# A change to a kernel

A Trainium2 kernel in Tile. Each change is traced through the code before it is run; then its result is given, and at the end why.

## The kernel

This version passes the check below.

~~~python
import heapq
from contextlib import ExitStack
import numpy as np
import concourse.bass as bass
import concourse.tile as tile
from concourse import bass_utils, mybir
F32 = mybir.dt.float32
F16 = mybir.dt.float16
BF = mybir.dt.bfloat16
I32 = mybir.dt.int32
U32 = mybir.dt.uint32
AF = mybir.ActivationFunctionType
ALU = mybir.AluOpType
AX = mybir.AxisListType
PSUM = bass.MemoryType.PSUM
DRAM = bass.MemoryType.DRAM
P = 128
NB = 8
D = 256
MAGIC = 12599808.0
RND = 12582912.0
OFF = {"q": 0, "k": 256, "v": 512, "g": 1024, "gk": 1536}
WID = {"q": 256, "k": 256, "v": 512, "g": 512, "gk": 16}
CW = 1552
NT = 39
CAP = 2048 + P
NROW = 8 * CAP + P
ROW = 264
WE = 3072
CST = [("idf", P), ("tri", P), ("up", P + 1), ("ltrif", P), ("rev", 8), ("ecap", 8), ("jj", NT), ("cj", NT), ("idsf", 16), ("trash", P)]
NCST = sum(k for _, k in CST)
GROUPS = 1, 2, 2, 2, 1
TAGS_A = {
    "A": (3, "ps_ws ptg py pt pt2 pz pd pq pv_ pg pa pax po pto pyo ph0 ph1 pyf"),
    "C": (2, "xT pq2 psc ptr pk ptc cT pout x2T pl pr pvv"),
    "D": (2, "psk"),
    "E": (1, "po2"),
}
TAGS_B = {
    "T": (1, "pcnt pt3x"),
    "H": (4, "phr ph0 ph1 pyf"),
    "G": (1, "pgr"),
    "Y": (2, "pyr"),
}
class Ctx:
    def psum(self, name, dt=F32):
        tag = self.tag[name]
        return self.ps.tile([P, 512 if dt == F32 else 1024], dt, tag=tag, name="p_" + name, bufs=self.pb[tag])
def bc(ap, shape):
    return ap.to_broadcast(shape)
def rsqrt(K, out, v, scale, eps, tag):
    nc = K.nc
    t = K.sm.tile([P, v.shape[1]], F32, tag="rq" + tag, name="rsq")
    nc.scalar.activation(t, v, AF.Ln, scale=scale, bias=K.eps[eps])
    nc.scalar.activation(out, t, AF.Exp, scale=-0.5)
OPT = {"lnl1": "a", "lnl2": "a", "xq0": "a", "xq1": "a", "xg": "a", "oq": "a", "kx": "a", "aX": "a", "gs": "v", "qhi": "a", "qlo": "v", "xThi": "a", "cThi": "a", "x2hi": "v", "x2T": "v", "quant0": "v", "quant1": "v", "quant2": "p", "quant3": "p", "v2": "v", "cu": "a", "x2lo": "p", "oqn": "p", "thg": "p", "g": "p"}
def affine(K, e, out, x, scale, bias):
    nc = K.nc
    if e == "a":
        f = AF.Copy if isinstance(bias, float) else AF.Identity
        nc.scalar.activation(out, x, f, scale=scale, bias=bias)
    else:
        (nc.vector if e == "v" else nc.gpsimd).tensor_scalar(out, x, scale, bias, ALU.mult, ALU.add)
def evac(K, e, out, x, bias=0.0):
    nc = K.nc
    if e == "a":
        nc.scalar.activation(out, x, AF.Copy, bias=bias) if bias else nc.scalar.copy(out, x)
    elif bias:
        nc.vector.tensor_scalar(out, x, bias, None, ALU.add)
    else:
        nc.vector.tensor_copy(out, x)
def eng(K, e):
    return {"v": K.nc.vector, "p": K.nc.gpsimd}[e]
def consts(K, A):
    nc, cp = K.nc, K.cp
    c = cp.tile([P, NCST], F32, name="cst")
    nc.scalar.dma_start(c, A["cst"])
    o = 0
    for n, k in CST:
        setattr(K, n, c[:, o : o + k])
        o += k
    K.idh = cp.tile([P, P], F16, name="idh")
    nc.vector.tensor_copy(K.idh, K.idf)
    K.ones = cp.tile([P, P], F32, name="ones")
    nc.gpsimd.memset(K.ones, 1.0)
    ep = cp.tile([P, 2], F32, name="ep")
    K.eps = {}
    for i, v in enumerate((1e-8, 1e-5)):
        nc.gpsimd.memset(ep[:, i : i + 1], v)
        K.eps[v] = ep[:, i : i + 1]
def s1_weights(K, A):
    nc = K.nc
    wp = K.s1w
    K.tern = wp.tile([P, 2, CW], F16, name="tern")
    K.two = wp.tile([P, 4, D], F16, name="two")
    K.tgk2 = wp.tile([16, D], F16, name="tgk2")
    K.n5 = wp.tile([P, 5, D], F32, name="n5")
    nc.scalar.dma_start(K.n5, A["n5"].partition_broadcast(P))
    lp = K.ld
    wall = lp.tile([P, 2, CW], F32, name="wall")
    nc.sync.dma_start(wall, A["wall"].rearrange("(k p) o -> p k o", p=P))
    wo = lp.tile([P, 4, D], F32, name="wo")
    nc.sync.dma_start(wo, A["wo"].rearrange("(k p) o -> p k o", p=P))
    wgk2 = lp.tile([16, D], F32, name="wgk2")
    nc.sync.dma_start(wgk2, A["wgk2"])
    K.ngk2 = wp.tile([P, 16], F32, name="ngk2")
    nc.sync.dma_start(K.ngk2, A["ngk2"].partition_broadcast(P))
    K.bgk2 = wp.tile([P, D], F32, name="bgk2")
    nc.sync.dma_start(K.bgk2, A["bgk2"].partition_broadcast(P))
    K.xb[1] = load_x(K, A, 1)
    K.no = wp.tile([P, 2 * D], F32, name="no")
    nc.sync.dma_start(K.no, A["no"].partition_broadcast(P))
    wsc = K.cp.tile([P, 7], F32, name="wsc")
    asum = lp.tile([P, 7], F32, name="asum")
    nc.gpsimd.memset(asum, 0.0)
    icnt = lp.tile([P, 7], F32, name="icnt")
    names = ["q", "k", "v", "g", "gk"]
    cnt = [65536, 65536, 131072, 131072, 4096, 4096, 131072]
    for i in range(7):
        nc.gpsimd.memset(icnt[:, i : i + 1], 1.0 / cnt[i])
    junk = lp.tile([P, 1024], BF, name="junk")
    for i, n in enumerate(names):
        w = WID[n]
        v = wall[:, :, OFF[n] : OFF[n] + w]
        if i in (2, 4):
            nc.vector.tensor_reduce(asum[:, i : i + 1], v, AX.XY, ALU.add, apply_absolute_value=True)
        else:
            nc.scalar.activation(junk[:, : 2 * w].rearrange("p (k o) -> p k o", k=2), v, AF.Abs, accum_out=asum[:, i : i + 1])
    nc.vector.tensor_reduce(asum[:16, 5:6], wgk2, AX.X, ALU.add, apply_absolute_value=True)
    nc.scalar.activation(junk.rearrange("p (k o) -> p k o", k=4), wo, AF.Abs, accum_out=asum[:, 6:7])
    ps = K.psum("ps_ws")
    nc.tensor.matmul(ps[:, :7], K.ones, asum, start=True, stop=True)
    nc.vector.tensor_tensor(wsc, ps[:, :7], icnt, ALU.mult)
    nc.vector.tensor_scalar(wsc, wsc, 1e-5, None, ALU.max)
    wr = lp.tile([P, 7], F32, name="wr")
    nc.vector.reciprocal(wr, wsc)
    K.cw = K.cp.tile([P, 7], F32, name="cw")
    nc.vector.tensor_scalar(K.cw, wsc, 512.0 / 127.0, None, ALU.mult)
    def ternary(out, src, sc, en):
        en.tensor_scalar(src, src, sc, RND, ALU.mult, ALU.add)
        nc.vector.tensor_scalar(out, src, -RND, -1.0, ALU.add, ALU.max)
        nc.vector.tensor_scalar(out, out, 1.0, None, ALU.min)
    for i in (4, 0, 1, 2, 3):
        n = names[i]
        w = WID[n]
        ternary(K.tern[:, :, OFF[n] : OFF[n] + w], wall[:, :, OFF[n] : OFF[n] + w], wr[:, i : i + 1],
                nc.vector if i in (4, 0, 1) else nc.gpsimd)
    ternary(K.tgk2, wgk2, wr[:16, 5:6], nc.vector)
    ternary(K.two, wo, wr[:, 6:7], nc.gpsimd)
def act_scales(K, am, rstd, tag):
    nc = K.nc
    _, n, m = am.shape
    mm = K.sm.tile([P, n, m], F32, tag=tag + "mm", name="mm")
    rb = bc(rstd.unsqueeze(2), [P, n, m])
    nc.vector.tensor_tensor(mm, am, rb, ALU.mult)
    nc.vector.tensor_scalar(mm, mm, 1e-5, None, ALU.max)
    s = K.sm.tile([P, n, m], F32, tag=tag + "s", name="s")
    nc.vector.reciprocal(s, mm)
    nc.vector.scalar_tensor_tensor(s, s, 127.0, rb, ALU.mult, ALU.mult)
    return s, mm
def layernorm(K, pre, out, tag):
    nc = K.nc
    st = K.sm.tile([P, 2, 6], F32, tag="lnst" + tag, name="lnst")
    mv = K.sm.tile([P, 2, 2], F32, tag="lnmv" + tag, name="lnmv")
    for c in range(2):
        nc.vector.bn_stats(st[:, c, :], pre[:, c, :])
        nc.vector.bn_aggr(mv[:, c, :], st[:, c, :])
    r = K.sm.tile([P, 2], F32, tag="lnr" + tag, name="lnr")
    rsqrt(K, r, mv[:, :, 1], 1.0, 1e-5, tag)
    nb = K.sm.tile([P, 2], F32, tag="lnb" + tag, name="lnb")
    nc.vector.scalar_tensor_tensor(nb, mv[:, :, 0], -1.0, r, ALU.mult, ALU.mult)
    for c in range(2):
        affine(K, OPT["ln" + tag], out[:, c, :], pre[:, c, :], r[:, c : c + 1], nb[:, c : c + 1])
def load_x(K, A, b):
    xb = K.s1.tile([P, 2, D], F32, tag="xb", name="xb", bufs=K.bf["xb"])
    K.nc.sync.dma_start(xb, A["x"][b * 256 : (b + 1) * 256, :].rearrange("(c p) d -> p c d", p=P))
    return xb
def stage1(K, A, b):
    nc, w, sm = K.nc, K.s1, K.sm
    xb = K.xb.pop(b) if b in K.xb else load_x(K, A, b)
    us = []
    am = sm.tile([P, 2, 5], F32, tag="am", name="am")
    ssq = sm.tile([P, 2], F32, tag="ssq", name="ssq")
    for c in range(2):
        junk = w.tile([P, D], BF, tag="junk", name="junk", bufs=1)
        nc.scalar.activation(junk, xb[:, c, :], AF.Square, accum_out=ssq[:, c : c + 1])
        u = w.tile([P, 5, D], F32, tag="u", name="u", bufs=K.bf["u"])
        nc.gpsimd.tensor_tensor(u, bc(xb[:, c : c + 1, :], [P, 5, D]), K.n5, ALU.mult)
        nc.vector.tensor_reduce(am[:, c, :], u, AX.X, ALU.max, apply_absolute_value=True)
        us.append(u)
    yield 9
    rstd = sm.tile([P, 2], F32, tag="rstd", name="rstd")
    rsqrt(K, rstd, ssq, 1.0 / D, 1e-8, "a")
    s, mm = act_scales(K, am, rstd, "m")
    dq = sm.tile([P, 2, 5], F32, tag="dq", name="dq", bufs=4)
    nc.vector.tensor_tensor(dq, mm, bc(K.cw[:, None, :5], [P, 2, 5]), ALU.mult)
    def quant(i, en, pt, o):
        for c in range(2):
            u = us[c][:, i, :]
            en.tensor_scalar(u, u, s[:, c, i : i + 1], MAGIC, ALU.mult, ALU.add)
            vh = u.bitcast(F16)[:, ::2]
            for k in range(2):
                nc.tensor.transpose(pt[:, o + k * 256 + c * P : o + k * 256 + (c + 1) * P], vh[:, k * P : (k + 1) * P], K.idh)
    pt = K.psum("ptg", F16)
    quant(4, nc.vector, pt, 0)
    xg = w.tile([P, 2, 256], F16, tag="xg", name="xg", bufs=1)
    evac(K, OPT["xg"], xg.rearrange("p k t -> p (k t)"), pt[:, :512], -3.0)
    yield 12
    py = K.psum("py")
    for c in range(2):
        for k in range(2):
            nc.tensor.matmul(py[:, c * 16 : c * 16 + 16], xg[:, k, c * P : (c + 1) * P], K.tern[:, k, OFF["gk"] :],
                             start=(k == 0), stop=(k == 1))
    S2 = [P, 2, 16]
    y1 = sm.tile(S2, F32, tag="y1", name="y1")
    nc.vector.tensor_tensor(y1, py[:, :32].rearrange("p (c r) -> p c r", c=2), bc(dq[:, :, 4:5], S2), ALU.mult)
    sq = sm.tile(S2, F32, tag="ysq", name="ysq")
    nc.vector.tensor_tensor(sq, y1, y1, ALU.mult)
    ms2 = sm.tile([P, 2], F32, tag="ms2", name="ms2")
    nc.vector.tensor_reduce(ms2, sq, AX.X, ALU.add)
    rs2 = sm.tile([P, 2], F32, tag="rs2", name="rs2")
    rsqrt(K, rs2, ms2, 1.0 / 16, 1e-8, "b")
    u2 = sm.tile(S2, F32, tag="yu2", name="yu2")
    nc.vector.tensor_tensor(u2, y1, bc(K.ngk2[:, None, :], S2), ALU.mult)
    am2 = sm.tile([P, 2, 1], F32, tag="pam2", name="pam2")
    nc.vector.tensor_reduce(am2, u2, AX.X, ALU.max, apply_absolute_value=True)
    s2, mm2 = act_scales(K, am2, rs2, "p2")
    dq2 = sm.tile([P, 2], F32, tag="pdq2", name="pdq2")
    nc.vector.tensor_scalar(dq2, mm2[:, :, 0], K.cw[:, 5:6], None, ALU.mult)
    nc.vector.tensor_tensor(u2, u2, bc(s2, S2), ALU.mult)
    nc.vector.tensor_scalar(u2, u2, MAGIC, None, ALU.add)
    yield 14
    skv = sm.tile([P, 2], F32, tag="skv", name="skv", bufs=4)
    nc.vector.tensor_tensor(skv, dq[:, :, 1], dq[:, :, 2], ALU.mult)
    so = sm.tile([P, 2], F32, tag="so", name="so", bufs=4)
    nc.vector.scalar_tensor_tensor(so, dq[:, :, 0], 0.125, dq[:, :, 3], ALU.mult, ALU.mult)
    ng = sm.tile([P, 2], F32, tag="ng", name="ng", bufs=4)
    nc.vector.tensor_scalar(ng, dq[:, :, 3], -1.0, None, ALU.mult)
    xq = w.tile([P, 4, 2, 256], F16, tag="xq", name="xq", bufs=K.bf["xq"])
    for i2 in range(2):
        pt = K.psum("pt", F16)
        quant(2 * i2, eng(K, OPT["quant%d" % (2 * i2)]), pt, 0)
        quant(2 * i2 + 1, eng(K, OPT["quant%d" % (2 * i2 + 1)]), pt, 512)
        evac(K, OPT["xq%d" % i2], xq[:, 2 * i2 : 2 * i2 + 2].rearrange("p a k t -> p (a k t)"), pt, -3.0)
    yield 16
    pt2 = K.psum("pt2", F16)
    for c in range(2):
        nc.tensor.transpose(pt2[:16, c * P : (c + 1) * P], u2[:, c, :].bitcast(F16)[:, ::2], K.idh)
    yq = w.tile([16, 256], F16, tag="yq", name="yq", bufs=1)
    nc.vector.tensor_scalar(yq, pt2[:16, :256], -3.0, None, ALU.add)
    pz = K.psum("pz")
    z = w.tile([P, 2, D], F32, tag="z", name="z", bufs=1)
    for c in range(2):
        nc.tensor.matmul(pz[:, c * D : (c + 1) * D], yq[:, c * P : (c + 1) * P], K.tgk2, start=True, stop=True)
        nc.vector.scalar_tensor_tensor(z[:, c, :], pz[:, c * D : (c + 1) * D], dq2[:, c : c + 1], K.bgk2, ALU.mult, ALU.add)
    e = w.tile([P, 2, D], F32, tag="ge", name="ge", bufs=1)
    nc.scalar.activation(e, z, AF.Abs)
    nc.scalar.activation(e, e, AF.Exp, scale=-1.0)
    nc.scalar.activation(e, e, AF.Ln, bias=1.0)
    nc.scalar.activation(z, z, AF.Relu, scale=-1.0)
    g = w.tile([P, 2, D], F32, tag="g", name="g", bufs=1)
    eng(K, OPT["g"]).tensor_tensor(g, z, e, ALU.add)
    yield 21
    eD = w.tile([P, 2, 257], F32, tag="eD", name="eD", bufs=1)
    eN = w.tile([P, 2, 256], F32, tag="eN", name="eN", bufs=1)
    for d in range(2):
        pd = K.psum("pd")
        nc.tensor.matmul(pd[:, 0:P], g[:, 0, d * P : (d + 1) * P], K.up[:, :P], start=True, stop=True)
        nc.tensor.matmul(pd[:, P : 2 * P + 1], g[:, 1, d * P : (d + 1) * P], K.up, start=True, stop=True)
        nc.scalar.activation(eD[:, d, :], pd[:, :257], AF.Exp)
        nc.scalar.activation(eN[:, d, :], pd[:, :256], AF.Exp, scale=-1.0)
    xf = sm.tile([P, 2], F32, tag="xf", name="xf")
    nc.vector.tensor_tensor(xf, eD[:, :, 127], eD[:, :, 256], ALU.mult)
    qt = w.tile([P, 2, 256], F32, tag="qt", name="qt", bufs=1)
    kt = w.tile([P, 2, 256], F32, tag="kt", name="kt", bufs=1)
    kx = w.tile([P, 2, P], F32, tag="kx", name="kx", bufs=1)
    for n, dst, ex, i in (("q", qt, eD, 0), ("k", kt, eN, 1)):
        pq = K.psum("pq")
        for d in range(2):
            for k in range(2):
                o = OFF[n] + d * P
                nc.tensor.matmul(pq[:, d * 256 : (d + 1) * 256], K.tern[:, k, o : o + P], xq[:, i, k, :], start=(k == 0), stop=(k == 1))
        nc.vector.tensor_tensor(dst, pq.rearrange("p (d t) -> p d t", d=2), ex[:, :, :256], ALU.mult)
    for d in range(2):
        affine(K, OPT["kx"], kx[:, d, :], kt[:, d, :P], xf[:, d : d + 1], 0.0)
    yield 25
    vs = w.tile([P, 2, 512], F32, tag="vs", name="vs", bufs=1)
    gg = []
    for c in range(2):
        pv = K.psum("pv_")
        for k in range(2):
            nc.tensor.matmul(pv, xq[:, 2, k, c * P : (c + 1) * P], K.tern[:, k, OFF["v"] : OFF["v"] + 512], start=(k == 0), stop=(k == 1))
        nc.scalar.activation(vs[:, c, :], pv, AF.Copy, scale=skv[:, c : c + 1])
        pg = K.psum("pg")
        for k in range(2):
            nc.tensor.matmul(pg, xq[:, 3, k, c * P : (c + 1) * P], K.tern[:, k, OFF["g"] : OFF["g"] + 512], start=(k == 0), stop=(k == 1))
        gs = w.tile([P, 512], F32, tag="gs", name="gs", bufs=2)
        evac(K, OPT["gs"], gs, pg)
        th = w.tile([P, 512], F32, tag="th", name="th", bufs=K.bf["th"])
        nc.scalar.activation(th, gs, AF.Exp, scale=ng[:, c : c + 1])
        nc.scalar.activation(th, th, AF.Ln, bias=1.0)
        nc.scalar.activation(th, th, AF.Exp, scale=-1.0)
        eng(K, OPT["thg"]).tensor_tensor(th, th, gs, ALU.mult)
        gg.append(th)
    yield 29
    triB = bc(K.tri[:, None, :], [P, 4, P])
    aD, aX = [], []
    for r in range(2):
        rs_ = slice(r * 64, r * 64 + 64)
        pa = K.psum("pa")
        for j in range(2):
            for c in range(2):
                cs = slice(c * P, (c + 1) * P)
                nc.tensor.matmul(pa[:, (2 * j + c) * P : (2 * j + c + 1) * P], kt[rs_, j, cs], qt[rs_, j, cs], start=True, stop=True)
        a = w.tile([P, 4, P], F32, tag=f"aD{r}", name="aD", bufs=1)
        nc.vector.tensor_tensor(a, pa.rearrange("p (h t) -> p h t", h=4), triB, ALU.mult)
        aD.append(a)
        pa = K.psum("pax")
        for j in range(2):
            nc.tensor.matmul(pa[:, j * P : (j + 1) * P], kx[rs_, j, :], qt[rs_, j, P:], start=True, stop=True)
        a = w.tile([P, 2, P], F32, tag=f"aX{r}", name="aX", bufs=1)
        evac(K, OPT["aX"], a, pa[:, : 2 * P].rearrange("p (h t) -> p h t", h=2))
        aX.append(a)
    yield 33
    am2 = sm.tile([P, 2, 1], F32, tag="am2", name="am2")
    ssq = sm.tile([P, 2], F32, tag="ssq2", name="ssq2")
    for c in range(2):
        po = K.psum("po")
        for h in range(4):
            hs = slice(h * P, (h + 1) * P)
            if c == 0:
                nc.tensor.matmul(po[:, hs], aD[h % 2][:, h // 2 * 2, :], vs[:, 0, hs], start=True, stop=True)
            else:
                nc.tensor.matmul(po[:, hs], aX[h % 2][:, h // 2, :], vs[:, 0, hs], start=True, stop=False)
                nc.tensor.matmul(po[:, hs], aD[h % 2][:, h // 2 * 2 + 1, :], vs[:, 1, hs], start=False, stop=True)
        o2 = gg[c]
        nc.vector.scalar_tensor_tensor(o2, po, so[:, c : c + 1], o2, ALU.mult, ALU.mult)
        junk = w.tile([P, 512], BF, tag="junk2", name="junk2", bufs=1)
        nc.scalar.activation(junk, o2, AF.Square, accum_out=ssq[:, c : c + 1])
        eng(K, OPT["oqn"]).tensor_tensor(o2, o2, K.no, ALU.mult)
        nc.vector.tensor_reduce(am2[:, c, :], o2, AX.X, ALU.max, apply_absolute_value=True)
    yield 40
    rs = sm.tile([P, 2], F32, tag="rs", name="rs")
    rsqrt(K, rs, ssq, 1.0 / 512, 1e-8, "c")
    s2, mm2 = act_scales(K, am2, rs, "o")
    dwo = sm.tile([P, 2], F32, tag="dwo", name="dwo")
    nc.vector.tensor_scalar(dwo, mm2[:, :, 0], K.cw[:, 6:7], None, ALU.mult)
    pt = K.psum("pto", F16)
    for c in range(2):
        v2 = gg[c]
        affine(K, OPT["v2"], v2, v2, s2[:, c, :], MAGIC)
        vh = v2.bitcast(F16)[:, ::2]
        for k in range(4):
            nc.tensor.transpose(pt[:, k * 256 + c * P : k * 256 + (c + 1) * P], vh[:, k * P : (k + 1) * P], K.idh)
    oq = w.tile([P, 4, 256], F16, tag="oq", name="oq", bufs=1)
    evac(K, OPT["oq"], oq.rearrange("p k t -> p (k t)"), pt, -3.0)
    yield 44
    py = K.psum("pyo")
    for c in range(2):
        for k in range(4):
            nc.tensor.matmul(py[:, c * D : (c + 1) * D], oq[:, k, c * P : (c + 1) * P], K.two[:, k, :], start=(k == 0), stop=(k == 3))
        nc.vector.scalar_tensor_tensor(xb[:, c, :], py[:, c * D : (c + 1) * D], dwo[:, c : c + 1], xb[:, c, :], ALU.mult, ALU.add)
    x1 = K.x1p.tile([P, 2, D], F32, tag="x1", name="x1", bufs=K.bf["x1"])
    layernorm(K, xb, x1, "l1")
    K.x1[b] = x1
    yield 49
def s2_prep(K, A):
    nc, cp = K.nc, K.s2c
    K.w4 = cp.tile([P, 2, 2, 4, D], F16, name="w4")
    K.bo = cp.tile([1, 2, D], F16, name="bo")
    K.bq = cp.tile([P, 2], F32, name="bq")
    nc.sync.dma_start(K.bq, A["bq"].rearrange("(c p) -> p c", p=P), allow_slow_non_contiguous=True)
    K.ra = cp.tile([P, 256], F32, name="ra")
    K.khl = K.dp.tile([2, D, NB * 77], F16, name="khl")
    K.vpd = K.dp.tile([NB, 77, 16, 32], F32, name="vpd")
    K.qst = [cp.tile([125, 16, 256], F16, name=f"qst{i}") for i in range(2)]
    K.kst = [cp.tile([125, 16, 77], F16, name=f"kst{i}") for i in range(2)]
    lp = K.ld
    if True:
        split_load(K, K.w4[:, 0].rearrange("p k q o -> p k (q o)"), K.w4[:, 1].rearrange("p k q o -> p k (q o)"), A["w4"].rearrange("(k p) o -> p k o", p=P))
        cx = lp.tile([P, 2, 2, NB * 77], F16, name="cx")
        split_load(K, cx[:, 0], cx[:, 1], A["ctxT"].rearrange("(k p) o -> p k o", p=P))
        yield 5
        bk = lp.tile([P, 2], F32, name="bk")
        nc.sync.dma_start(bk, A["bk"].rearrange("(c p) -> p c", p=P), allow_slow_non_contiguous=True)
        bv = lp.tile([77, D], F32, name="bv")
        nc.sync.dma_start(bv, A["bv"].partition_broadcast(77))
        bo = lp.tile([1, D], F32, name="bof")
        nc.sync.dma_start(bo, A["bo"].unsqueeze(0))
        nc.vector.tensor_copy(K.bo[:, 0], bo)
        nc.vector.tensor_tensor(K.bo[:, 1], bo, K.bo[:, 0], ALU.subtract)
        mi = lp.tile([P, 2, 77], I32, name="mi")
        nc.sync.dma_start(mi, A["mask"].rearrange("(c p) k -> p c k", p=P))
        mf = lp.tile([P, 2, 77], F32, name="mf")
        nc.vector.tensor_copy(mf, mi)
        nc.vector.tensor_scalar(mf, mf, 0.0, None, ALU.not_equal)
        ra = lp.tile([P, 2], F32, name="ra_")
        nc.vector.tensor_reduce(ra, mf, AX.X, ALU.max)
        dg = lp.tile([P, 2, P], F32, name="dg")
        for c in range(2):
            nc.vector.tensor_scalar(dg[:, c, :], K.idf, ra[:, c : c + 1], None, ALU.mult)
        pt = K.psum("ptr")
        nc.tensor.matmul(pt[:, :256], K.ones, dg.rearrange("p c t -> p (c t)"), start=True, stop=True)
        nc.vector.tensor_copy(K.ra, pt[:, :256])
        mti = lp.tile([77, 256], I32, name="mti")
        nc.sync.dma_start(mti, A["maskT"])
        mtf = lp.tile([77, 256], F32, name="mtf")
        nc.vector.tensor_copy(mtf, mti)
        neg = lp.tile([77, 256], F16, name="neg")
        nc.vector.tensor_scalar(neg, mtf, 0.0, -30000.0, ALU.is_equal, ALU.mult)
        for i in range(2):
            yield 10 + i
            nc.sync.dma_start(K.qst[i][48:125, :, :], bc(neg.unsqueeze(1), [77, 16, 256]))
            nc.sync.dma_start(K.kst[i][48:125, :, :], bc(K.idh[:77, None, :77], [77, 16, 77]))
        yield 15
        kh = lp.tile([P, 2, 2, NB * 77], F16, name="kh")
        H = NB * 77 // 2
        for d in range(2):
            for n in range(2):
                yield 15 + 3 * (2 * d + n)
                pk = K.psum("pk")
                i = 0
                for wi, xi in ((0, 0), (0, 1), (1, 0)):
                    for k in range(2):
                        nc.tensor.matmul(pk[:, :H], K.w4[:, wi, k, 1, d * P : (d + 1) * P], cx[:, xi, k, n * H : (n + 1) * H],
                                         start=(i == 0), stop=(i == 5))
                        i += 1
                nc.scalar.activation(kh[:, d, 0, n * H : (n + 1) * H], pk[:, :H], AF.Identity, bias=bk[:, d : d + 1])
                nc.vector.scalar_tensor_tensor(kh[:, d, 1, n * H : (n + 1) * H], pk[:, :H], bk[:, d : d + 1],
                                               kh[:, d, 0, n * H : (n + 1) * H], ALU.add, ALU.subtract)
        for d in range(2):
            nc.sync.dma_start(K.khl[:, d * P : (d + 1) * P, :].rearrange("a p t -> p a t"), kh[:, d])
        for b in range(NB):
            yield 30 + 3 * b
            pv = K.psum("pvv")
            i = 0
            for xi, wi in ((0, 0), (0, 1), (1, 0)):
                for k in range(2):
                    nc.tensor.matmul(pv[:77, :D], cx[:, xi, k, b * 77 : (b + 1) * 77], K.w4[:, wi, k, 2, :], start=(i == 0), stop=(i == 5))
                    i += 1
            vp = lp.tile([77, 16, 32], F32, tag="vp", name="vp", bufs=2)
            nc.gpsimd.memset(vp, 0.0)
            nc.gpsimd.memset(vp[:, :, 16:17], 1.0)
            nc.vector.tensor_tensor(vp[:, :, :16], pv[:77, :D].rearrange("p (h d) -> p h d", d=16), bv.rearrange("p (h d) -> p h d", d=16), ALU.add)
            nc.sync.dma_start(K.vpd[b], vp)
def split_T(K, src, name, w, bufs):
    nc = K.nc
    pt = K.psum(name)
    for c in range(2):
        for k in range(2):
            nc.tensor.transpose(pt[:, k * 256 + c * P : k * 256 + (c + 1) * P], src[:, c, k * P : (k + 1) * P], K.idf)
    t = w.tile([P, 2, 2, 256], F16, tag=name, name=name, bufs=bufs)
    ptv = pt.rearrange("p (k t) -> p k t", k=2)
    evac(K, OPT[name + "hi"], t[:, 0], ptv)
    nc.vector.tensor_tensor(t[:, 1], ptv, t[:, 0], ALU.subtract)
    return t
def stage2(K, A, b):
    nc, w = K.nc, K.s2
    x1 = K.x1[b]
    qst, kst = K.qst[b % 2], K.kst[b % 2]
    for r, hl in ((0, 0), (16, 0), (32, 1)):
        nc.sync.dma_start(kst[r : r + 16, :, :], K.khl[hl, :, b * 77 : (b + 1) * 77].rearrange("(h r) k -> r h k", r=16))
    vp = w.tile([77, 16, 32], F32, tag="vp", name="vpl", bufs=2)
    nc.sync.dma_start(vp, K.vpd[b])
    xT = split_T(K, x1, "xT", w, 1)
    pq = K.psum("pq2")
    q = w.tile([P, 2, 2, 256], F16, tag="qhl", name="qhl", bufs=1)
    qf = w.tile([P, 2, 256], F32, tag="qf", name="qf", bufs=1)
    for d in range(2):
        o = pq[:, d * 256 : (d + 1) * 256]
        i = 0
        for wi, xi in ((0, 0), (0, 1), (1, 0)):
            for k in range(2):
                nc.tensor.matmul(o, K.w4[:, wi, k, 0, d * P : (d + 1) * P], xT[:, xi, k, :], start=(i == 0), stop=(i == 5))
                i += 1
        nc.vector.scalar_tensor_tensor(qf[:, d, :], o, K.bq[:, d : d + 1], K.ra, ALU.add, ALU.mult)
    evac(K, OPT["qhi"], q[:, 0], qf)
    eng(K, OPT["qlo"]).tensor_tensor(q[:, 1], qf, q[:, 0], ALU.subtract)
    qd = K.dp.tile([2, D, 256], F16, tag="qd", name="qd", bufs=2)
    for hl in range(2):
        nc.sync.dma_start(qd[hl].rearrange("(d p) t -> p d t", p=P), q[:, hl])
    for r, hl in ((0, 0), (16, 1), (32, 0)):
        nc.sync.dma_start(qst[r : r + 16, :, :], qd[hl].rearrange("(h r) t -> r h t", r=16))
    yield 10
    m = K.sm.tile([P, 2, 16], F32, tag="m", name="m")
    for c in range(2):
        for h0, nh in ((0, 6), (6, 6), (12, 4)):
            ps = K.psum("psc")
            for h in range(h0, h0 + nh):
                nc.tensor.matmul(ps[:, (h - h0) * 77 : (h - h0 + 1) * 77], qst[0:125, h, c * P : (c + 1) * P], kst[0:125, h, :], start=True, stop=True)
            nc.vector.tensor_reduce(m[:, c, h0 : h0 + nh], ps[:, : nh * 77].rearrange("p (h k) -> p h k", h=nh), AX.X, ALU.max)
    yield 16
    mh = K.sm.tile([P, 2, 16], F16, tag="mh", name="mh")
    nc.vector.tensor_scalar(mh, m, -1.0, None, ALU.mult)
    ctx = w.tile([P, 2, D], F32, tag="ctx", name="ctx", bufs=1)
    for g in range(2):
        yield 22 + 5 * g
        po = K.psum("po2")
        for hp in range(4):
            ps = K.psum("psk")
            pe = w.tile([77, 2, 256], F32, tag="pe", name="pe", bufs=K.bf["pe"])
            for j in range(2):
                h = g * 8 + hp * 2 + j
                nc.tensor.matmul(ps[:77, j * 256 : (j + 1) * 256], kst[0:125, h, :], qst[0:125, h, :], start=True, stop=False)
                for c in range(2):
                    nc.tensor.matmul(ps[:77, j * 256 + c * P : j * 256 + (c + 1) * P], bc(mh[:, c, h : h + 1], [P, 77]), K.idh, start=False, stop=(c == 1))
            nc.scalar.activation(pe, ps[:77, :].rearrange("p (j t) -> p j t", j=2), AF.Exp, scale=0.25)
            for j in range(2):
                hh = hp * 2 + j
                r = (hh % 4) * 32
                nc.tensor.matmul(po[r : r + 32, (hh // 4) * 256 : (hh // 4 + 1) * 256], vp[:, g * 8 + hh, :], pe[:, j, :], start=True, stop=True, tile_position=(0, r))
        cu = w.tile([P, 2, 256], F32, tag="cu", name="cu", bufs=2)
        evac(K, OPT["cu"], cu, po.rearrange("p (a t) -> p a t", a=2))
        pt = K.psum("ptc")
        for c in range(2):
            for a in range(2):
                nc.tensor.transpose(pt[:, (2 * c + a) * P : (2 * c + a + 1) * P], cu[:, a, c * P : (c + 1) * P], K.idf)
        ptv = pt.rearrange("p (c h e) -> p c h e", c=2, e=32)
        rc = K.sm.tile([P, 2, 8], F32, tag="rc", name="rc")
        nc.vector.reciprocal(rc, ptv[:, :, :, 16])
        nc.vector.tensor_tensor(ctx[:, :, g * P : (g + 1) * P].rearrange("p c (h e) -> p c h e", e=16), ptv[:, :, :, :16],
                                bc(rc.unsqueeze(3), [P, 2, 8, 16]), ALU.mult)
    yield 32
    cT = split_T(K, ctx, "cT", w, 1)
    yield 36
    po = K.psum("pout")
    for c in range(2):
        for hl in range(2):
            nc.tensor.matmul(po[:, c * D : (c + 1) * D], K.oneh[:1, :], K.bo[:, hl], start=(hl == 0), stop=False)
        i = 1
        for xi, wi in ((0, 0), (0, 1), (1, 0)):
            for k in range(2):
                nc.tensor.matmul(po[:, c * D : (c + 1) * D], cT[:, xi, k, c * P : (c + 1) * P], K.w4[:, wi, k, 3, :], start=False, stop=(i == 6))
                i += 1
    x1b = w.tile([P, 2, D], F32, tag="x1b", name="x1b", bufs=1)
    nc.vector.tensor_tensor(x1b, po.rearrange("p (c d) -> p c d", c=2), x1, ALU.add)
    r0, nr = K.rg[b]
    o = 2 * (b - r0)
    if b == r0:
        K.xr = K.s2b.tile([P, 2 * nr, ROW], U32, tag="xrow", name="xrow", bufs=2)
        K.pl = K.sm.tile([P, 2 * nr, 8], F32, tag="pl", name="plg")
    x2 = x1b
    layernorm(K, x1b, x2, "l2")
    nc.sync.dma_start(K.acc[b * 256 : (b + 1) * 256, :].rearrange("(c p) d -> p c d", p=P), x2)
    yield 43
    xh = K.xr.bitcast(F16)[:, o : o + 2, : 2 * D].rearrange("p c (a d) -> p c a d", a=2)
    evac(K, OPT["x2hi"], xh[:, :, 0], x2)
    eng(K, OPT["x2lo"]).tensor_tensor(xh[:, :, 1], x2, xh[:, :, 0], ALU.subtract)
    pt = K.psum("x2T", F16)
    for c in range(2):
        for i in range(4):
            nc.tensor.transpose(pt[:, i * 256 + c * P : i * 256 + (c + 1) * P], xh[:, c, i // 2, i % 2 * P : (i % 2 + 1) * P], K.idh)
    xT = K.s2b.tile([P, 2, 2, 256], F16, tag="x2T", name="x2T", bufs=K.bf["x2T"])
    evac(K, OPT["x2T"], xT.rearrange("p a k t -> p (a k t)"), pt)
    nc.sync.dma_start(K.x2d[b], xT)
    pl = K.psum("pl")
    for c in range(2):
        i = 0
        for xi, wi in ((0, 0), (0, 1), (1, 0)):
            for k in range(2):
                nc.tensor.matmul(pl[:, c * 8 : c * 8 + 8], xT[:, xi, k, c * P : (c + 1) * P], K.gw[:, wi, k, :], start=(i == 0), stop=(i == 5))
                i += 1
    nc.vector.tensor_copy(K.pl[:, o : o + 2, :], pl[:, :16].rearrange("p (c e) -> p c e", c=2))
    yield 46
def ffn(K, wa, wc, xT, mode, w):
    nc = K.nc
    N = 256
    g = w.tile([P, 2, 4, N], F16, tag="gsh", name="gsh", bufs=1)
    for q in range(2):
        hs = []
        for half in range(2):
            ph = K.psum("ph%d" % half)
            for j in range(2):
                o = half * 512 + (q * 2 + j) * P
                i = 0
                for wi, xi in ((0, 0), (0, 1), (1, 0)):
                    for k in range(2):
                        nc.tensor.matmul(ph[:, j * N : (j + 1) * N], wa(wi, k, o), xT[:, xi, k, :], start=(i == 0), stop=(i == 5))
                        i += 1
            hs.append(ph)
            yield 5 * (2 * q + half)
        a = w.tile([P, 512], F32, tag="fa", name="fa", bufs=2)
        if mode == "silu":
            nc.scalar.activation(a, hs[0], AF.Silu)
        else:
            nc.scalar.activation(a, hs[0], AF.Exp, scale=-1.0)
            nc.scalar.activation(a, a, AF.Ln, bias=1.0)
            nc.scalar.activation(a, a, AF.Exp, scale=-1.0)
            nc.vector.tensor_tensor(a, a, hs[0], ALU.mult)
        nc.vector.tensor_tensor(a, a, hs[1], ALU.mult)
        av = a.rearrange("p (j t) -> p j t", j=2)
        nc.scalar.copy(g[:, 0, q * 2 : q * 2 + 2], av)
        nc.gpsimd.tensor_tensor(g[:, 1, q * 2 : q * 2 + 2], av, g[:, 0, q * 2 : q * 2 + 2], ALU.subtract)
    yield 18
    py = K.psum("pyf")
    for c in range(2):
        i = 0
        for gi, wi in ((0, 0), (0, 1), (1, 0)):
            for k in range(4):
                nc.tensor.matmul(py[:, c * D : (c + 1) * D], g[:, gi, k, c * P : (c + 1) * P], wc(wi, k), start=(i == 0), stop=(i == 11))
                i += 1
    K.py = py
def moe_consts(K, A):
    nc, cp = K.nc, K.cp
    K.ws = cp.tile([P, 2, WE], F16, name="ws")
    K.gw = cp.tile([P, 2, 2, 8], F16, name="gw")
    K.gb = cp.tile([P, 8], F32, name="gb")
    nc.sync.dma_start(K.gb, A["gb"].partition_broadcast(P))
    K.ltri = cp.tile([P, P], F16, name="ltri")
    nc.vector.tensor_copy(K.ltri, K.ltrif)
    K.oneh = cp.tile([P, P], F16, name="oneh")
    nc.gpsimd.memset(K.oneh, 1.0)
    K.cum = cp.tile([P, 8], F16, name="cum")
    nc.gpsimd.memset(K.cum, 0.0)
    K.ids = cp.tile([P, 16], U32, name="ids")
    nc.vector.tensor_copy(K.ids, K.idsf)
    zrow = cp.tile([P, ROW], U32, name="zrow")
    nc.gpsimd.memset(zrow.bitcast(F32), 0.0)
    K.xd = K.dp.tile([2048 + P, ROW], U32, name="xd")
    nc.sync.dma_start(K.xd[2048:, :], zrow)
    K.xl = K.dp.tile([NROW, 1], U32, name="xl")
    lf = cp.tile([P, P], U32, name="lf")
    nc.vector.tensor_copy(lf, K.trash)
    for i in range(0, NROW // P, P):
        n = min(P, NROW // P - i)
        nc.sync.dma_start(K.xl[i * P : (i + n) * P, :].rearrange("(t p) o -> t (p o)", p=P), lf[:n])
    K.acc = K.dp.tile([2048 + P, D], F32, name="acc")
    nc.sync.dma_start(K.acc[2048:, :], zrow[:, :256].bitcast(F32))
    K.x2d = K.dp.tile([NB, P, 2, 2, 256], F16, name="x2d")
def moe_prep(K, A):
    nc = K.nc
    gwf = K.ld.tile([P, 2, 8], F32, name="gwf")
    nc.sync.dma_start(gwf, A["gwT"].rearrange("(k p) e -> p k e", p=P))
    nc.vector.tensor_copy(K.gw[:, 0], gwf)
    nc.vector.tensor_tensor(K.gw[:, 1], gwf, K.gw[:, 0], ALU.subtract)
def split_load(K, hi, lo, src):
    nc = K.nc
    nc.gpsimd.dma_start(hi, src, max_dma_last_dim=4096)
    nc.vector.tensor_scalar(lo, hi, -1.0, None, ALU.mult)
    nc.gpsimd.dma_start(lo, src, accum_op=ALU.add, max_dma_last_dim=4096)
def route(K, A, b, nb):
    n = 2 * nb
    nc, w, sm = K.nc, K.s2, K.sm
    xru = K.xr
    S3 = [P, n, 8]
    def t3(n, dt=F32):
        return sm.tile(S3, dt, tag="r_" + n, name="r_" + n, bufs=1)
    def t2(n):
        return sm.tile([P, S3[1]], F32, tag="r_" + n, name="r_" + n, bufs=1)
    mx, ls, ex, sm_, rc, p_, bi = t2("mx"), t3("ls"), t3("ex"), t2("sm"), t2("rc"), t3("p"), t3("bi")
    nc.vector.tensor_reduce(mx, K.pl, AX.X, ALU.max)
    nc.vector.tensor_tensor(ls, K.pl, bc(mx.unsqueeze(2), S3), ALU.subtract)
    nc.scalar.activation(ex, ls, AF.Exp)
    nc.vector.tensor_reduce(sm_, ex, AX.X, ALU.add)
    nc.vector.reciprocal(rc, sm_)
    nc.vector.tensor_tensor(p_, ex, bc(rc.unsqueeze(2), S3), ALU.mult)
    nc.vector.tensor_tensor(bi, p_, bc(K.gb[:, None, :], S3), ALU.add)
    rev = bc(K.rev[:, None, :], S3)
    ohs = []
    for j in range(2):
        m, eq, r, oh = t2(f"m{j}"), t3(f"eq{j}"), t2(f"r{j}"), t3(f"oh{j}")
        nc.vector.tensor_reduce(m, bi, AX.X, ALU.max)
        nc.vector.tensor_tensor(eq, bi, bc(m.unsqueeze(2), S3), ALU.is_equal)
        nc.vector.tensor_tensor(eq, eq, rev, ALU.mult)
        nc.vector.tensor_reduce(r, eq, AX.X, ALU.max)
        nc.vector.tensor_tensor(oh, rev, bc(r.unsqueeze(2), S3), ALU.is_equal)
        ohs.append(oh)
        if j == 0:
            bi2 = t3("bi2")
            nc.vector.scalar_tensor_tensor(bi2, oh, -1e30, bi, ALU.mult, ALU.add)
            bi = bi2
    selh = t3("selh", F16)
    nc.vector.tensor_tensor(selh, ohs[0], ohs[1], ALU.add)
    nc.vector.tensor_tensor(xru[:, :, 256:264].bitcast(F32), p_, selh, ALU.mult)
    nc.sync.dma_start(K.xd[b * 256 : (b + nb) * 256, :].rearrange("(c p) r -> p c r", p=P), xru)
    pr = K.psum("pr")
    for c in range(n):
        o = pr[:, c * 8 : c * 8 + 8]
        nc.tensor.matmul(o, K.ltri, selh[:, c, :], start=True, stop=False)
        for c2 in range(c):
            nc.tensor.matmul(o, K.oneh, selh[:, c2, :], start=False, stop=False)
        nc.tensor.matmul(o, K.oneh, K.cum, start=False, stop=True)
    cs = sm.tile([P, 8], F32, tag="r_cs2", name="r_cs2", bufs=1)
    nc.vector.tensor_reduce(cs, selh.rearrange("p c e -> p e c"), AX.X, ALU.add)
    nc.vector.tensor_tensor(K.cum, K.cum, cs, ALU.add)
    rk = t3("rk")
    nc.vector.tensor_tensor(rk, pr[:, : 8 * n].rearrange("p (c e) -> p c e", c=n), bc(K.ecap[:, None, :], S3), ALU.add)
    pos = sm.tile([P, 2, n], F32, tag="r_pos", name="r_pos", bufs=1)
    for j in range(2):
        t = t3(f"pt{j}")
        nc.vector.tensor_tensor(t, ohs[j], rk, ALU.mult)
        nc.vector.tensor_reduce(pos[:, j, :], t, AX.X, ALU.add)
    posu = sm.tile([P, 2, n], U32, tag="r_posu", name="r_posu", bufs=2)
    nc.vector.tensor_copy(posu, pos)
    for j in range(2):
        for c in range(n):
            nc.gpsimd.indirect_dma_start(K.xl, bass.IndirectOffsetOnAxis(ap=posu[:, j, c : c + 1], axis=0), K.ids[:, 2 * b + c : 2 * b + c + 1], None)
def shared(K, A, b, mode):
    nc, w = K.nc, K.s2b
    ws = K.ws
    wa = ws[:, :, :2048].rearrange("p a (k o) -> p a k o", k=2)
    wc = ws[:, :, 2048:].rearrange("p a (k o) -> p a k o", k=4)
    ac = w.tile([P, 2, D], F32, tag="ac", name="ac", bufs=1)
    xT = w.tile([P, 2, 2, 256], F16, tag="xsh", name="xsh", bufs=2)
    nc.sync.dma_start(xT, K.x2d[b])
    av = K.acc[b * 256 : (b + 1) * 256, :].rearrange("(c p) d -> p c d", p=P)
    nc.sync.dma_start(ac, av)
    yield from ffn(K, lambda wi, k, o: wa[:, wi, k, o : o + P], lambda wi, k: wc[:, wi, k, :], xT, mode, w)
    nc.vector.tensor_tensor(ac, K.py.rearrange("p (c d) -> p c d", c=2), ac, ALU.add)
    nc.sync.dma_start(av, ac)
def table(K, A):
    nc, cp = K.nc, K.s3
    ps = K.psum("pcnt")
    nc.tensor.matmul(ps[:, :8], K.oneh, K.cum, start=True, stop=True)
    cnt = cp.tile([P, 8], F32, name="cnt")
    nc.vector.tensor_copy(cnt, ps[:, :8])
    te = cp.tile([P, 9], F32, name="te")
    nc.vector.memset(te[:, 0:1], 0.0)
    nt = cp.tile([P, 8], F32, name="nt")
    nc.vector.tensor_scalar(nt, cnt, 1.0 / 128, 127.0 / 128 - 0.5 + 1.0 / 256, ALU.mult, ALU.add)
    nc.vector.tensor_scalar(nt, nt, RND, -RND, ALU.add, ALU.add)
    for e in range(8):
        nc.vector.tensor_tensor(te[:, e + 1 : e + 2], te[:, e : e + 1], nt[:, e : e + 1], ALU.add)
    S = [P, 9, NT]
    ge = cp.tile(S, F32, name="ge")
    nc.vector.tensor_tensor(ge, bc(K.jj[:, None, :], S), bc(te.unsqueeze(2), S), ALU.is_ge)
    S = [P, 8, NT]
    K.oh = cp.tile([P, NT, 8], F32, name="oh")
    nc.vector.tensor_tensor(K.oh.rearrange("p j e -> p e j"), ge[:, :8], ge[:, 1:], ALU.subtract)
    ce = cp.tile([P, 8], F32, name="ce")
    nc.vector.scalar_tensor_tensor(ce, te[:, :8], -128.0, K.ecap, ALU.mult, ALU.add)
    tt = cp.tile([P, NT, 8], F32, name="tt")
    nc.vector.tensor_tensor(tt, K.oh, bc(ce[:, None, :], [P, NT, 8]), ALU.mult)
    r = cp.tile([P, NT], F32, name="rr_")
    nc.vector.tensor_reduce(r, tt, AX.X, ALU.add)
    nc.vector.scalar_tensor_tensor(r, K.jj, 128.0, r, ALU.mult, ALU.add)
    t = cp.tile([P, NT], F32, name="tj")
    nc.vector.tensor_tensor(t, ge[:, 8, :], K.cj, ALU.mult)
    nc.vector.tensor_tensor(r, r, t, ALU.add)
    K.ri = cp.tile([P, NT], I32, name="ri")
    nc.vector.tensor_copy(K.ri, r)
    ex = cp.tile([P, NT], F32, name="exj")
    nc.vector.tensor_reduce(ex, ge[:, 1:8].rearrange("p e j -> p j e"), AX.X, ALU.add)
    K.ei = cp.tile([P, NT], I32, name="ei")
    nc.vector.tensor_copy(K.ei, ex)
def routed(K, A):
    nc, w, wr = K.nc, K.s3, K.wr
    for j in range(NT):
        row = nc.sync.value_load(K.ri[0:1, j : j + 1], min_val=0, max_val=8 * CAP)
        e = nc.tensor.value_load(K.ei[0:1, j : j + 1], min_val=0, max_val=7)
        il = w.tile([P, 1], U32, tag="il", name="il", bufs=NT)
        nc.sync.dma_start(il, K.xl[bass.ds(row, P), :])
        xr = w.tile([P, ROW], U32, tag="xr", name="xr", bufs=5)
        nc.gpsimd.indirect_dma_start(xr, None, K.xd, bass.IndirectOffsetOnAxis(ap=il, axis=0))
        xh = xr.bitcast(F16)
        pt = K.psum("pt3x", F16)
        for i in range(4):
            nc.tensor.transpose(pt[:, i * P : (i + 1) * P], xh[:, i * P : (i + 1) * P], K.idh)
        xT = w.tile([P, 2, 2, P], F16, tag="xTr", name="xTr", bufs=3)
        nc.scalar.copy(xT.rearrange("p a k t -> p (a k t)"), pt[:, :512])
        tw = w.tile([P, 8], F32, tag="tw", name="tw", bufs=3)
        ws = w.tile([P, 1], F32, tag="ws", name="ws", bufs=3)
        nc.vector.tensor_tensor(tw, xr[:, 256:264].bitcast(F32), K.oh[:, j, :], ALU.mult)
        nc.vector.tensor_reduce(ws, tw, AX.X, ALU.add)
        hs = []
        for half in range(2):
            ph = K.psum("phr")
            i = 0
            for k in range(2):
                for xi, wi in ((0, 0), (0, 1), (1, 0)):
                    o = k * 1024 + half * 512
                    nc.tensor.matmul(ph, xT[:, xi, k, :], wr[:, bass.ds(e, 1), wi, o : o + 512].rearrange("p a o -> p (a o)"),
                                     start=(i == 0), stop=(i == 5))
                    i += 1
            hs.append(ph)
        a = w.tile([P, 512], F32, tag="fr", name="fr", bufs=3)
        nc.scalar.activation(a, hs[0], AF.Silu)
        nc.vector.scalar_tensor_tensor(a, hs[1], ws, a, ALU.mult, ALU.mult)
        ah = w.tile([P, 2, 512], F16, tag="ah", name="ah", bufs=2)
        nc.vector.tensor_copy(ah[:, 0], a)
        nc.vector.tensor_tensor(ah[:, 1], a, ah[:, 0], ALU.subtract)
        pg = K.psum("pgr", F16)
        for i in range(8):
            nc.tensor.transpose(pg[:, i * P : (i + 1) * P], ah[:, i // 4, i % 4 * P : (i % 4 + 1) * P], K.idh)
        g = w.tile([P, 2, 512], F16, tag="gr", name="gr", bufs=2)
        nc.vector.tensor_copy(g.rearrange("p a t -> p (a t)"), pg)
        py = K.psum("pyr")
        i = 0
        for k in range(4):
            for gi, wi in ((0, 0), (0, 1), (1, 0)):
                o = 2048 + k * D
                nc.tensor.matmul(py[:, :D], g[:, gi, k * P : (k + 1) * P], wr[:, bass.ds(e, 1), wi, o : o + D].rearrange("p a o -> p (a o)"),
                                 start=(i == 0), stop=(i == 11))
                i += 1
        y = w.tile([P, D], F32, tag="yr", name="yr", bufs=3)
        nc.scalar.copy(y, py[:, :D])
        nc.gpsimd.indirect_dma_start(K.acc, bass.IndirectOffsetOnAxis(ap=il, axis=0), y, None, compute_op=ALU.add)
def final(K, A):
    nc, w = K.nc, K.s3
    v = lambda ap, b: ap[b * 256 : (b + 1) * 256, :].rearrange("(c p) d -> p c d", p=P)
    st = w.tile([P, 2 * NB, 6], F32, name="fst")
    mv = w.tile([P, 2 * NB, 2], F32, name="fmv")
    r = w.tile([P, 2 * NB], F32, name="frs")
    nb = w.tile([P, 2 * NB], F32, name="fnb")
    H = NB // 2
    for h in range(2):
        fin = []
        for b in range(h * H, (h + 1) * H):
            a = w.tile([P, 2, D], F32, tag="fin", name="fin", bufs=NB)
            nc.sync.dma_start(a, v(K.acc, b))
            for c in range(2):
                nc.vector.bn_stats(st[:, 2 * b + c, :], a[:, c, :])
                nc.vector.bn_aggr(mv[:, 2 * b + c, :], st[:, 2 * b + c, :])
            fin.append((b, a))
        hs = slice(2 * H * h, 2 * H * (h + 1))
        rsqrt(K, r[:, hs], mv[:, hs, 1], 1.0, 1e-5, "f")
        nc.vector.scalar_tensor_tensor(nb[:, hs], mv[:, hs, 0], -1.0, r[:, hs], ALU.mult, ALU.mult)
        for b, a in fin:
            for c in range(2):
                i = 2 * b + c
                if c == 0:
                    nc.scalar.activation(a[:, c, :], a[:, c, :], AF.Identity, scale=r[:, i : i + 1], bias=nb[:, i : i + 1])
                else:
                    nc.vector.tensor_scalar(a[:, c, :], a[:, c, :], r[:, i : i + 1], nb[:, i : i + 1], ALU.mult, ALU.add)
            nc.sync.dma_start(v(A["out"], b), a)
def interleave(streams):
    heap = [(t, i, t, g) for i, (t, g) in enumerate(streams)]
    heapq.heapify(heap)
    n = len(heap)
    while heap:
        now, i, t0, g = heapq.heappop(heap)
        try:
            dt = next(g)
        except StopIteration as e:
            for t, g2 in e.value or ():
                heapq.heappush(heap, (now + t, n, now + t, g2))
                n += 1
            continue
        heapq.heappush(heap, (t0 + dt, i, t0, g))
SC = {"T": 30, "s1": 1.8, "s2": 1.8, "d2": 0, "sh": 1.0, "ex": 4.0, "gap": 0}
def body(tc, A):
    nc = tc.nc
    K = Ctx()
    K.nc, K.tc = nc, tc
    K.bf = {"xb": 4, "u": 2, "xq": 2, "th": 4, "x1": 3, "pe": 2, "x2T": 2}
    K.x1 = {}
    nc.scalar.preload_act_table_set("natural_log_exp_and_others")
    SH = 7
    with ExitStack() as es:
        K.cp = es.enter_context(tc.tile_pool(name="cp", bufs=1))
        K.sm = es.enter_context(tc.tile_pool(name="sm", bufs=2))
        K.dp = es.enter_context(tc.tile_pool(name="dp", bufs=1, space=DRAM))
        esp = ExitStack()
        K.tag = {n: t for t, (_, ns) in TAGS_A.items() for n in ns.split()}
        K.pb = {t: k for t, (k, _) in TAGS_A.items()}
        K.ps = esp.enter_context(tc.tile_pool(name="ps", bufs=1, space=PSUM))
        es2 = ExitStack()
        K.s2c = es2.enter_context(tc.tile_pool(name="s2c", bufs=1))
        es1 = ExitStack()
        K.s1w = es1.enter_context(tc.tile_pool(name="s1w", bufs=1, side="right"))
        K.s1 = es1.enter_context(tc.tile_pool(name="s1", bufs=1, side="right"))
        K.xb = {0: load_x(K, A, 0)}
        consts(K, A)
        K.x1p = es2.enter_context(tc.tile_pool(name="x1p", bufs=1))
        esl = ExitStack()
        K.ld = esl.enter_context(tc.tile_pool(name="ld", bufs=1))
        s1_weights(K, A)
        K.nw = 0
        pin = tc.keep_in_program_order
        K.rg = {}
        b = 0
        for n in GROUPS:
            for i in range(n):
                K.rg[b + i] = (b, n)
            b += n
        def experts():
            for i in range(16):
                e, h = divmod(i, 2)
                hi, lo = K.wr[:, e, 0], K.wr[:, e, 1]
                if h == 0:
                    pin(nc.gpsimd.dma_start(hi, A["wffn"][e], max_dma_last_dim=4096))
                    nc.vector.tensor_scalar(lo, hi, -1.0, None, ALU.mult)
                else:
                    pin(nc.gpsimd.dma_start(lo, A["wffn"][e], accum_op=ALU.add, max_dma_last_dim=4096))
                yield SC["ex"] * (i + 1)
        def scaled(g, f, lab):
            r = 0
            for r in g:
                yield r * f
        def prep():
            moe_consts(K, A)
            yield from s2_prep(K, A)
            moe_prep(K, A)
            esl.close()
            K.s2 = es2.enter_context(tc.tile_pool(name="s2", bufs=1, reuse_waits="tile"))
            K.s2b = es2.enter_context(tc.tile_pool(name="s2b", bufs=1, reuse_waits="tile"))
        def s1(b):
            yield from scaled(stage1(K, A, b), SC["s1"], b)
            if b == 4:
                split_load(K, K.ws[:, 0], K.ws[:, 1], A["wffn"][8])
            more = [(SC["d2"], s2(b))]
            if b == NB - 1:
                es1.close()
                K.s4 = es.enter_context(tc.tile_pool(name="s4", bufs=1, side="right", reuse_waits="tile"))
                K.wr = K.s4.tile([P, 8, 2, WE], F16, name="wr")
                more += [(SC["d2"], experts()), (SC["d2"], early())]
            return more
        def s2(b):
            yield from scaled(stage2(K, A, b), SC["s2"], b)
            if b == K.rg[b][0] + K.rg[b][1] - 1:
                route(K, A, *K.rg[b])
            done.add(b)
        def early():
            t = 0
            for b in range(SH):
                while b not in done:
                    t += 1
                    yield t
                for r in shared(K, A, b, "exp"):
                    yield t + r * SC["sh"]
                t += 24 * SC["sh"]
        done = set()
        interleave([(b * SC["T"], s1(b)) for b in range(NB)] + [(20, prep())])
        es2.close()
        esp.close()
        K.tag = {n: t for t, (_, ns) in TAGS_B.items() for n in ns.split()}
        K.pb = {t: k for t, (k, _) in TAGS_B.items()}
        K.ps = es.enter_context(tc.tile_pool(name="ps2", bufs=1, space=PSUM, reuse_waits="tile"))
        K.s3 = es.enter_context(tc.tile_pool(name="s3", bufs=1, reuse_waits="tile"))
        K.s2b = K.s3
        table(K, A)
        for b in range(SH, NB):
            for _ in shared(K, A, b, "silu"):
                pass
        routed(K, A)
        final(K, A)
def host(inputs):
    f = {k: np.asarray(v) for k, v in inputs.items()}
    a = lambda n: f["L0_attn_" + n]
    o = {}
    o["x"] = f["x"].reshape(2048, 256)
    o["wall"] = np.concatenate([a("wq").T, a("wk").T, a("wv").T, a("wg").T, a("wgk1").T], axis=1)
    o["wo"] = a("wo").T
    o["wgk2"] = a("wgk2").T
    o["n5"] = np.stack([a("nq"), a("nk"), a("nv"), a("ng"), a("ngk1")])
    o["no"], o["ngk2"], o["bgk2"] = a("no"), a("ngk2"), a("bgk2")
    z = lambda n: f["L0_xattn_" + n]
    o["w4"] = np.concatenate([z("W_q").T, z("W_k").T, z("W_v").T, z("W_o").T], axis=1)
    o["bq"], o["bk"], o["bv"], o["bo"] = z("b_q"), z("b_k"), z("b_v"), z("b_o")
    o["ctxT"] = f["ctx_1024"].reshape(8 * 77, 256).T
    o["mask"] = f["mask_1x1xSxS2_if1"].reshape(256, 77)
    o["maskT"] = o["mask"].T
    s = np.arange(P)[:, None]
    t = np.arange(P)[None, :]
    one = np.ones((P, 1))
    e = np.arange(8)[None, :]
    j = np.arange(NT)[None, :]
    c = {
        "idf": np.eye(P), "tri": s <= t, "ltrif": s < t,
        "up": np.concatenate([(s <= t).astype(np.float32) - (s <= 63), s <= 63], axis=1) / -16.0,
        "rev": one * (8 - e), "ecap": one * (e * CAP), "jj": one * j, "cj": one * (8 * CAP - 128 * j),
        "idsf": s + 128 * np.arange(16)[None, :], "trash": 2048 + t + 0 * s,
    }
    o["cst"] = np.concatenate([c[n] for n, _ in CST], axis=1).astype(np.float32)
    m = lambda n: f["L0_ffn_" + n]
    rows = lambda w, k: np.swapaxes(np.swapaxes(w, -1, -2).reshape(-1, k, P, w.shape[-2]), 1, 2)
    w1, w3, w2 = (np.concatenate([m("w" + n), m("sw" + n)[None]], axis=0) for n in "132")
    o["wffn"] = np.concatenate([np.concatenate([rows(w1, 2), rows(w3, 2)], axis=3).reshape(9, P, 2048), rows(w2, 4).reshape(9, P, 1024)], axis=2)
    o["gwT"], o["gb"] = m("gate_w").T, m("gate_bias")
    return {k: np.ascontiguousarray(v) for k, v in o.items()}
_OUT = ("out_0_dram", (2048, 256))
def kernel(**inputs):
    import concourse.bacc as _bacc
    from concourse.bass_utils import run_bass_kernel_spmd as _run
    nc = _bacc.Bacc("TRN2", target_bir_lowering=False, num_devices=1)
    arrays, A = {}, {}
    for name, a in host(inputs).items():
        arrays[f"in_{name}_dram"] = a
        A[name] = nc.dram_tensor(f"in_{name}_dram", a.shape, mybir.dt.from_np(a.dtype), kind="ExternalInput").ap()
    A["out"] = nc.dram_tensor(_OUT[0], _OUT[1], F32, kind="ExternalOutput").ap()
    with tile.TileContext(nc, schedule_with_timeline_sim=True) as tc:
        body(tc, A)
    r = _run(nc, [arrays], core_ids=[0])
    return r.results[0][_OUT[0]].reshape(8, 256, 256)
~~~

## The check

Each version is built for the chip and then run in the instruction-level simulator with its race detector on. The run must end, and the outputs must be finite and agree with the reference within bounds. A version can fail by a data race, a semaphore race, a deadlock, NaN or inf, wrong values, a read of memory that it has not written, or a refusal by the build. The simulator fills memory that was never written with NaN and refuses most reads of bytes that still belong to an earlier tile. Tile gives a tile its slot at its first write; tiles of one tag take their slots in the order in which the code first writes them, while other ready work may be reordered; a deadlock over slots is found when the kernel is built. The race detector takes semaphore waits and drains, with what follows from them, as order. Queue order serves between TensorE's matmuls and transposes, except in the row-tile case below; on another engine it does not order a compute instruction's write after an earlier compute instruction's read, whatever the distance. It also counts as data races, when nothing orders them, two engines on one PSUM bank and 32-partition quadrant, reads included; two matmuls from different row tiles of one tiling mode into one bank and quadrant; and two Pool instructions in which different Q7 cores both read or both write the same 16 partitions, the cores being counted from each operand's start partition. A wait on an engine's compute instruction covers its earlier compute instructions. Most reads of SBUF or PSUM bytes last written under another tensor's name are refused, padding included.

## Change 1, to the kernel above

~~~diff
--- before.py
+++ after.py
@@ -73,6 +73,8 @@
     return {"v": K.nc.vector, "p": K.nc.gpsimd}[e]
 def consts(K, A):
     nc, cp = K.nc, K.cp
+    K.n5 = K.s1w.tile([P, 5, D], F32, name="n5")
+    nc.scalar.dma_start(K.n5, A["n5"].partition_broadcast(P))
     c = cp.tile([P, NCST], F32, name="cst")
     nc.scalar.dma_start(c, A["cst"])
     o = 0
@@ -94,8 +96,6 @@
     K.tern = wp.tile([P, 2, CW], F16, name="tern")
     K.two = wp.tile([P, 4, D], F16, name="two")
     K.tgk2 = wp.tile([16, D], F16, name="tgk2")
-    K.n5 = wp.tile([P, 5, D], F32, name="n5")
-    nc.scalar.dma_start(K.n5, A["n5"].partition_broadcast(P))
     lp = K.ld
     wall = lp.tile([P, 2, CW], F32, name="wall")
     nc.sync.dma_start(wall, A["wall"].rearrange("(k p) o -> p k o", p=P))
@@ -141,6 +141,7 @@
         nc.vector.tensor_scalar(out, src, -RND, -1.0, ALU.add, ALU.max)
         nc.vector.tensor_scalar(out, out, 1.0, None, ALU.min)
     for i in (4, 0, 1, 2, 3):
+        yield 10 if i == 4 else 30
         n = names[i]
         w = WID[n]
         ternary(K.tern[:, :, OFF[n] : OFF[n] + w], wall[:, :, OFF[n] : OFF[n] + w], wr[:, i : i + 1],
@@ -635,7 +636,7 @@
     nc.vector.tensor_tensor(K.gw[:, 1], gwf, K.gw[:, 0], ALU.subtract)
 def split_load(K, hi, lo, src):
     nc = K.nc
-    nc.gpsimd.dma_start(hi, src, max_dma_last_dim=4096)
+    K.tc.keep_in_program_order(nc.gpsimd.dma_start(hi, src, max_dma_last_dim=4096))
     nc.vector.tensor_scalar(lo, hi, -1.0, None, ALU.mult)
     nc.gpsimd.dma_start(lo, src, accum_op=ALU.add, max_dma_last_dim=4096)
 def route(K, A, b, nb):
@@ -864,7 +865,6 @@
         K.x1p = es2.enter_context(tc.tile_pool(name="x1p", bufs=1))
         esl = ExitStack()
         K.ld = esl.enter_context(tc.tile_pool(name="ld", bufs=1))
-        s1_weights(K, A)
         K.nw = 0
         pin = tc.keep_in_program_order
         K.rg = {}
@@ -920,7 +920,7 @@
                     yield t + r * SC["sh"]
                 t += 24 * SC["sh"]
         done = set()
-        interleave([(b * SC["T"], s1(b)) for b in range(NB)] + [(20, prep())])
+        interleave([(b * SC["T"], s1(b)) for b in range(NB)] + [(0, s1_weights(K, A)), (20, prep())])
         es2.close()
         esp.close()
         K.tag = {n: t for t, (_, ns) in TAGS_B.items() for n in ns.split()}
~~~

### Trace

1. Hunks in order.
   - `consts`: allocates `K.n5` in `K.s1w` and loads it on the scalar queue, ahead of `cst`.
   - `s1_weights`: the old `K.n5` allocation and load go.
   - `s1_weights` loop: `yield 10 if i == 4 else 30` makes the function a generator. This touches the moments at which `K.tern`, `K.tgk2` and `K.two` are written.
   - `split_load`: the first Pool DMA is wrapped in `keep_in_program_order`.
   - `body`: the direct call `s1_weights(K, A)` goes.
   - `interleave`: gains `(0, s1_weights(K, A))` at index 8; `prep()` moves to index 9.

2. `K.n5`. `K.s1w` is entered before `consts(K, A)` is called, so the attribute exists. The shape `[P, 5, D]` and the source are unchanged. The first reader is the Pool `tensor_tensor(u, ..., K.n5, ALU.mult)` in `stage1`, traced after `consts`. This closes with the DMA line now in `consts`.

3. `interleave`'s clock. An entry is `(now, i, t0, g)` and is pushed back at `t0 + dt`, so yields are absolute offsets from the stream's start, not increments. For `s1_weights`, `t0 = 0`: the first yield puts it at 10, and each of the four `yield 30` puts it at 30. Stream `s1(0)` has `t0 = 0` and factor `SC["s1"]` = 1.8, so its yields 9, 12, 14, 16, 21 fall at 16.2, 21.6, 25.2, 28.8, 37.8.

4. First trips by hand.
   - Time 0, index 0: `stage1(0)` runs to `yield 9`. It reads `xb`, `K.n5` and `K.eps` material only. `K.xb` holds key 0, so the pop is good.
   - Time 0, index 8: `s1_weights` runs through the weight loads, `K.xb[1]`, `asum`, `ps_ws`, `wsc`, `wr` and `K.cw`, and stops at `yield 10`.
   - Time 10: the `i = 4` ternary writes the `gk` columns of `K.tern`; then `i = 0` yields 30.
   - Time 16.2: `stage1(0)` reads `K.cw`, which was written at time 0. The `ptg` allocation follows `ps_ws` in tag A, with three slots.
   - Time 20: `prep()` starts and uses `K.ld`, which is still open.
   - Time 21.6: the `py` matmul reads `K.tern[:, k, OFF["gk"] :]`, written at 10. `K.ngk2` was loaded at time 0. Good.
   - Time 25.2: `skv`, `so`, `ng` and `xq` read `dq` and `us` only.

5. Time 28.8, the section after `yield 16`. It issues `nc.tensor.matmul(pz[:, c * D : (c + 1) * D], yq[:, c * P : (c + 1) * P], K.tgk2, start=True, stop=True)`. Who has written `K.tgk2` by then? Its only writer is `ternary(K.tgk2, wgk2, wr[:16, 5:6], nc.vector)`, placed after the whole `for i in (4, 0, 1, 2, 3)` loop. That loop is suspended at the yield for `i = 0`, due at 30. Since 28.8 < 30, the matmul is traced first, while `K.tgk2` has been allocated and never written.

6. Could the dependency tracker still order the write first? Dependencies come from access history in traced order. The read finds no earlier write, and the later `ternary` becomes a write after that read. So the matmul cannot wait for the ternary values. Tile gives a slot at the first write, and this read comes before any write. The printed lines do not show whether the builder objects to this or the simulator does. Either way it is a read of a tile nobody has written.

7. Remaining consumers.
   - At 30 the pops are index 1 (`s1(1)` to its first yield), then index 8 repeatedly at 30 until it ends, then index 9. So `q`, `k`, `v`, `g`, `K.tgk2` and `K.two` are all traced at 30.
   - `K.tern` for `q` and `k` is read at 37.8, after 30. `v` and `g` are read at 45, `K.two` at 79.2. These are in order.
   - `K.tgk2` is the one miss, and only for batch 0: batch 1 reaches that section at 30 + 28.8 = 58.8.
   - `esl.close()` runs only after all of `s2_prep`, whose last yield is at 20 + 51 = 71, so `wall`, `wo` and `wgk2` are still live at 30.

8. `split_load`. The accumulating DMA to `lo` still follows the vector write of `lo`, which reads `hi`. The wrapper changes scheduling order, not the tracked dependencies. No fault appears here.

9. Weighing. One fault stands: batch 0's `pz` matmul reads `K.tgk2` 1.2 clock units before its writer is traced. Scheduling does not remove it, because the traced order fixes it. The read of unwritten memory should be met before any NaN could spread to an output; a refusal at build is the second possibility, and a stall over the missing slot the third. The forecast is a failure by a read of never-written memory.

Verdict before the run: it reads memory that it has not written, or goes out of bounds (chance of passing: 3 in 100).

### Result

The version read memory that it had not written, or went out of bounds.

~~~text
RuntimeError: Attempt to read data for sbuf tensor tgk2_109 (id: 20) accessed memory that's uninitialized
~~~

## Trying a fix

Step 5 already found it: the message's tgk2_109 is `K.tgk2`, read by batch 0's `pz` matmul at 28.8, before its `ternary`, suspended until 30. Its writer must be traced earlier; placing it before the loop's first yield keeps the staged `K.tern` writes.

~~~diff
--- before.py
+++ after.py
@@ -141,4 +141,5 @@
         nc.vector.tensor_scalar(out, src, -RND, -1.0, ALU.add, ALU.max)
         nc.vector.tensor_scalar(out, out, 1.0, None, ALU.min)
+    ternary(K.tgk2, wgk2, wr[:16, 5:6], nc.vector)
     for i in (4, 0, 1, 2, 3):
         yield 10 if i == 4 else 30
@@ -147,5 +148,4 @@
         ternary(K.tern[:, :, OFF[n] : OFF[n] + w], wall[:, :, OFF[n] : OFF[n] + w], wr[:, i : i + 1],
                 nc.vector if i in (4, 0, 1) else nc.gpsimd)
-    ternary(K.tgk2, wgk2, wr[:16, 5:6], nc.vector)
     ternary(K.two, wo, wr[:, 6:7], nc.gpsimd)
 def act_scales(K, am, rstd, tag):
~~~

`K.tgk2` is now written at time 0, after `wgk2` has been reduced and `wr` computed, so the matmul at 28.8 finds its writer. The other weights are traced at 30, before reads at 37.8, 45 and 79.2. No tile or byte is added. The remaining risk is a scheduling fault hidden so far, from the pinned Pool DMA or the weights interleaved with `prep()`; that seems small. Chance of passing: 90 in 100.

The patched version passed the check.

The run confirms that tracing this `ternary` before `pz` removes the fault, and no hidden scheduling fault showed; the patched version was not run on a chip. The patch cures the fault. It gives up the deferral of this one write, which now precedes the `gk` ternary, while the staged `K.tern` and `K.two` writes stay. One sentence of the try is too wide: not all the other weights are traced at 30, since the `gk` columns of `K.tern` are traced at 10, before their read at 21.6. The recounted times show no other place to mend.

## Why change 1 failed

The deciding rule is that tile access history in traced order makes the dependencies: a read with no earlier write has nothing to wait for. It comes from the way Tile records accesses, and `heapq` sets that order here. In the passing kernel `s1_weights(K, A)` ran in full before `interleave`, which protected this read. A chip would be harmed too: the matmul would take whatever bytes lay there as weights, because nothing in the code loads them first.

The trace in hindsight. The forecast was right, and step 5 decided it. The result settles step 6's doubt about who objects: the program was built and the run's read check refused it.

Step 4 has two false details. "It reads `xb`, `K.n5` and `K.eps` material only" is wrong, since the first `rsqrt`, which uses `K.eps`, comes after `yield 9`. "`skv`, `so`, `ng` and `xq` read `dq` and `us` only" is wrong, since `quant` also reads `s` and `K.idh`. Neither touches the cause. Step 7's statement that `K.tgk2` is the one miss holds: the patched version moved that write alone and passed.

No step rested on left-out lines.

To carry over. When setup code that ran to completion becomes a generator in a timed interleave, compute for each tensor it fills, or for each part of one that is written in parts, the trace time of its writer and of the first reader of those bytes, with scale factors applied, including the writes placed after the loop that yields.
